# A change to a kernel

A Trainium2 kernel in raw Bass. Each change is traced through the code before it is run; then its result is given, and at the end why.

## The inputs

The reference program's inputs, by name, type and shape:

~~~text
x: float32 [16, 64, 512]
ctx_1024: float32 [16, 1601, 512]
L0_xattn_Wq1: float32 [512, 512]
L0_xattn_Wk1: float32 [512, 512]
L0_xattn_Wv1: float32 [512, 512]
L0_xattn_Wq2: float32 [512, 512]
L0_xattn_Wk2: float32 [512, 512]
L0_xattn_Wv2: float32 [512, 512]
L0_xattn_fc1_w: float32 [512, 512]
L0_xattn_fc1_b: float32 [512]
L0_xattn_fc2_w: float32 [512, 512]
L0_xattn_fc2_b: float32 [512]
L0_xattn_ln1_g: float32 [512]
L0_xattn_ln1_b: float32 [512]
L0_xattn_ln2_g: float32 [512]
L0_xattn_ln2_b: float32 [512]
L0_xattn_ln3_g: float32 [512]
L0_xattn_ln3_b: float32 [512]
L0_attn_W_in: float32 [1536, 512]
L0_attn_conv_w: float32 [768, 4]
L0_attn_conv_b: float32 [768]
L0_attn_W_gates: float32 [1536, 768]
L0_attn_b_gates: float32 [1536]
L0_attn_forget_base: float32 [768]
L0_attn_W_out: float32 [512, 768]
L0_ffn_gate_w: float32 [8, 512]
L0_ffn_gate_proj_w: float32 [8, 1024, 512]
L0_ffn_up_proj_w: float32 [8, 1024, 512]
L0_ffn_down_proj_w: float32 [8, 512, 1024]
~~~

## The kernel

This version passes the check below. Parts that the changes do not touch are left out, as marked.

~~~python
from contextlib import ExitStack
import concourse.bass as bass
from concourse import mybir
from concourse.alu_op_type import AluOpType as ALU
ACT = mybir.ActivationFunctionType
AX_X = mybir.AxisListType.X
F32 = mybir.dt.float32
U32 = mybir.dt.uint32
I16 = mybir.dt.int16
P = 128
B, S, D = 16, 64, 512
T = B * S
NT = T // P
DC = D // P
SK = 1601
KT = SK // P
TAIL = SK - KT * P
KB = KT // 4
HID = 768
HC = HID // P
NE, TOPK, FF = 8, 2, 1024
FC = FF // P
CAP = int(1.25 * T / NE)
SLOTS = TOPK * CAP
NS = -(-SLOTS // P)
LAST = SLOTS - (NS - 1) * P
TRASH = NE * SLOTS
EPS = 1e-5
SCALE = float((D // 16) ** -0.5)
NEG = -1e38
CB = 3
ATANH_TERMS = 9
def dense_groups():
    g = [("m1", c) for c in range(DC)]
    g += [("t0", i) for i in range(NT)]
    g += [("gt", c, h) for h in range(2) for c in range(DC)]
    g += [("e", h) for h in range(2)]
    g += [("v", i) for i in range(NT)]
    g += [("len", h) for h in range(2)]
    g += [("m2", c) for c in range(DC)]
    g += [("pt", i) for i in range(NT)]
    g += [("z", i) for i in range(NT)]
    g += [("t1", i) for i in range(NT)]
    g += [("q", c, h) for h in range(2) for c in range(DC)]
    g += [("z2", i) for i in range(NT)]
    g += [("t2", i) for i in range(NT)]
    g += [("f1", c, h) for h in range(2) for c in range(DC)]
    g += [("f2", i) for i in range(NT)]
    g += [("t4", i) for i in range(NT)]
    g += [("xh", c, h) for c in range(HC) for h in range(2)]
    g += [("ga", c, h) for c in range(HC) for h in range(2)]
    g += [("fg", c, h) for c in range(HC) for h in range(2)]
    g += [("ig", c, h) for h in range(2) for c in range(HC)]
    g += [("wo", i) for i in range(NT)]
    g += [("t5", i) for i in range(NT)]
    g += [("lg",), ("rk",)]
    return g
def perceiver_program(nc, a, out):
    with ExitStack() as ctx:
        def sb(name, shape, dt=F32):
            return ctx.enter_context(nc.sbuf_tensor(name, shape, dt))
        def sem(name):
            return ctx.enter_context(nc.semaphore(name))
        ps = ctx.enter_context(nc.psum_tensor("ps", [P, 8, 512], F32))
# ... lines 65 to 67 left out
        def bank(*g):
            return ps[:, group_at[g][0], :]
        def wait_bank_free(pe, *g):
            k, use = group_at[g]
            if use:
                pe.wait_ge(evacuated[k], use)
        def wait_filled(eng, *g):
            eng.wait_ge(filled[group_at[g][0]], group_at[g][1] + 1)
        def wait_evacuated(eng, *g):
            eng.wait_ge(evacuated[group_at[g][0]], group_at[g][1] + 1)
        def signals_filled(ins, *g):
            ins.then_inc(filled[group_at[g][0]], 1)
        def signals_evacuated(ins, *g):
            ins.then_inc(evacuated[group_at[g][0]], 1)
        xr = sb("xr", [P, NT, D])
        hr = sb("hr", [P, NT, D])
        hT = sb("hT", [P, DC, T])
        ident = sb("ident", [P, P])
# ... lines 86 to 90 left out
        ones = sb("ones", [P, P])
# ... lines 92 to 121 left out
        s_cnt = sb("s_cnt", [S, CB, 8])
        BIG = 34920
        big = sb("big", [P, BIG])
        def at(off, *shape):
            n = 1
            for x in shape:
                n *= x
            assert off + n <= BIG, (off, shape)
            v = big[:, off:off + n]
            if len(shape) == 2:
                v = v.rearrange("p (a b) -> p a b", b=shape[1])
            return v
        wq1T, wk1T, m1 = at(6656, DC, D), at(8704, DC, D), at(10752, DC, D)
        wq2T, wk2T, gT = at(12800, DC, D), at(14848, DC, D), at(16896, DC, T)
        wv1, sP, m2, vv = at(20992, DC, D), at(23040, NT, P), at(24064, DC, D), at(26112, NT, D)
        ne, pad, sT = at(6656, NT, P), at(7680, NT, P), at(16896, NT, P)
        zeros = at(33316, D)
        CW = (KT + 1) * D
        cbuf = [at(j * CW, KT + 1, D) for j in range(CB)]
        cT = [hT[:, :, 0:512], hT[:, :, 512:1024]]
        qT = at(19968, DC, T)
        es = [at(24064 + j * SK, SK) for j in range(CB)]
        pts = at(28867, KT + 1, S)
        qs = [at(29699 + j * 256, DC, S) for j in range(CB)]
        kidx, wv2, kpad = at(30467, 801).bitcast(I16), at(31268, DC, D), at(33316, SK)
        fc1, fc2, f1T = at(6656, DC, D), at(8704, DC, D), at(24064, DC, T)
        wga, win, alp = at(0, HC, 2 * HID), at(13312, DC, 2 * HID), at(13312, HC, T)
        xhc, gel = at(19456, HC, T), at(25600, HC, T)
        bet = [at(9216 + c * T, T) if c < 4 else at(31744 + (c - 4) * T, T) for c in range(HC)]
        wout = hT[:].rearrange("p c t -> p (c t)")[:, 0:HC * D].rearrange("p (c d) -> p c d", d=D)
# ... lines 152 to 154 left out
        EW = 2 * DC * FF + FC * D
        wg = [at(j * EW, DC, FF) for j in range(2)]
        wu = [at(j * EW + DC * FF, DC, FF) for j in range(2)]
        wd = [at(j * EW + 2 * DC * FF, FC, D) for j in range(2)]
        hid = [at(2 * EW + j * FC * SLOTS, FC, SLOTS) for j in range(2)]
        ye = [at(29696 + j * NS * D, NS, D) for j in range(2)]
        yg = [at(32768 + j * 2 * D, TOPK, D) for j in range(2)]
        xe = [hflat[:, j * NS * D:(j + 1) * NS * D].rearrange("p (s d) -> p s d", d=D) for j in range(2)]
        htf = hT[:].rearrange("p c t -> p (c t)")
        xeT = [htf[:, j * DC * SLOTS:(j + 1) * DC * SLOTS].rearrange("p (c s) -> p c s", s=SLOTS)
               for j in range(2)]
        sg = [htf[:, 2560 + j * SLOTS:2560 + (j + 1) * SLOTS] for j in range(2)]
        xs = nc.dram_tensor("xs", (TRASH + TOPK * T, D), F32, kind="Internal").ap()
        ys = nc.dram_tensor("ys", (TRASH, D), F32, kind="Internal").ap()
        x_in = [sem(f"x_in{j}") for j in range(4)]
        consts_in, lnw_in, wq1_in, wq2_in, wv1_in = map(sem, ("consts_in", "lnw_in", "wq1_in", "wq2_in", "wv1_in"))
        wv2_in, fc_in, win_in, wga_in, wout_in = map(sem, ("wv2_in", "fc_in", "win_in", "wga_in", "wout_in"))
# ... lines 172 to 176 left out
        ctx_in = [sem(f"ctx_in{j}") for j in range(CB)]
        q_ready, tp_done, tp_act, tp_dve, e_done, e_evac = map(
            sem, ("q_ready", "tp_done", "tp_act", "tp_dve", "e_done", "e_evac"))
        cnt_ne, cnt_done, len_done, sm_step, exp_done = map(sem, ("cnt_ne", "cnt_done", "len_done", "sm_step", "exp_done"))
        pt_done, pt_evac, o_done, o_evac = map(sem, ("pt_done", "pt_evac", "o_done", "o_evac"))
# ... lines 182 to 194 left out
        LAC_STEPS = 2 + 3 + 2 + 2 * (ATANH_TERMS - 2) + 4
        block = ctx.enter_context(nc.Block())
        @block.sync
        def _(sp):
            def load(dst, src, signal):
                sp.dma_start(dst, src).then_inc(signal, 16)
            def weights(dst, src, signal):
                load(dst, src.rearrange("(c p) n -> p c n", p=P), signal)
# ... lines 203 to 219 left out
            def load_context(n, j):
                rows = a["ctx"][bass.ds(n, 1), :, :].rearrange("o k d -> (o k) d")
                load(cbuf[j][:, 0:KT, :], rows[0:KT * P, :].rearrange("(p k) d -> p k d", k=KT), ctx_in[j])
                load(cbuf[j][0:TAIL, KT, :], rows[KT * P:SK, :], ctx_in[j])
            load_context(0, 0)
            for h in range(2):
                for c in range(DC):
                    wait_evacuated(sp, "q", c, h)
            load_context(1, 1)
            load_context(2, 2)
            with sp.Fori(0, 4) as i:
                for j in range(CB):
                    sp.wait_ge(o_done, i * CB + (j + 1))
                    load_context(i * CB + (CB + j), j)
            sp.wait_ge(o_done, 13)
            load_context(15, 0)
            sp.wait_ge(o_done, 14)
            weights(fc1, a["fc1_w"], fc_in)
            weights(fc2, a["fc2_w"], fc_in)
            sp.wait_ge(o_done, 15)
            weights(win, a["w_inT"], win_in)
            for i in range(NT):
                wait_filled(sp, "f2", i)
            weights(wga, a["w_gatesT"], wga_in)
            for c in range(HC):
                for h in range(2):
                    wait_filled(sp, "ga", c, h)
            weights(wout, a["w_outT"], wout_in)
            def load_expert(n, j):
                one = a["w_gate"][bass.ds(n, 1), :, :].rearrange("o d f -> (o d) f")
                weights(wg[j], one, wgu_in[j])
                one = a["w_up"][bass.ds(n, 1), :, :].rearrange("o d f -> (o d) f")
                weights(wu[j], one, wgu_in[j])
            def load_down(n, j):
                one = a["w_down"][bass.ds(n, 1), :, :].rearrange("o f d -> (o f) d")
                weights(wd[j], one, wd_in[j])
            def load_rows(n, j):
                rows = xs[bass.ds(n * SLOTS, SLOTS), :]
                load(xe[j][:, 0:NS - 1, :], rows[0:(NS - 1) * P, :].rearrange("(s p) d -> p s d", p=P), xe_in[j])
                load(xe[j][0:LAST, NS - 1, :], rows[(NS - 1) * P:SLOTS, :], xe_in[j])
            for c in range(HC):
                for h in range(2):
                    wait_filled(sp, "ig", c, h)
            load_expert(0, 0)
            sp.wait_ge(gated, 2 * HC)
            load_down(0, 0)
            load_expert(1, 1)
            load_down(1, 1)
            sp.wait_ge(scattered, 16 * NT * TOPK)
            load_rows(0, 0)
            load_rows(1, 1)
# ... lines 271 to 284 left out
        def _(pe):
            def product(g, cols, pairs):
                wait_bank_free(pe, *g)
                for k, (lhsT, rhs) in enumerate(pairs):
                    mm = nc.tensor.matmul(bank(*g)[:, 0:cols], lhsT, rhs, start=(k == 0), stop=(k == len(pairs) - 1))
                signals_filled(mm, *g)
            def transpose_rows(g, rows):
                wait_bank_free(pe, *g)
                for c in range(DC):
                    mm = nc.tensor.transpose(bank(*g)[:, c * P:(c + 1) * P], rows[:, c * P:(c + 1) * P], ident[:])
                signals_filled(mm, *g)
            def tok(i):
                return slice(i * P, (i + 1) * P)
            def half(h):
                return slice(h * 512, (h + 1) * 512)
# ... lines 300 to 352 left out
            def transpose_block(n, j, kb, first=False):
                if kb == 0:
                    pe.wait_ge(ctx_in[j], n["ctx"])
                if kb == KB:
                    pe.wait_ge(tp_act, n["n"] * 6 + 5)
                    for d in range(DC):
                        mm = nc.tensor.transpose(ps[:, 0, d * TAIL:(d + 1) * TAIL],
                                                 cbuf[j][0:TAIL, KT, d * P:(d + 1) * P], ident[0:TAIL, 0:TAIL])
                    mm.then_inc(tp_done, 1)
                    return
                for d in range(DC):
                    if d < 2 and not (first and kb == 0):
                        pe.wait_ge(tp_act, n["n"] * 6 + (2 * kb - 1 + d))
                        if d == 0 and kb == 0:
                            pe.wait_ge(tp_dve, n["n"] * 7)
                    if d >= 2 and not (first and kb == 0):
                        pe.wait_ge(tp_dve, n["n"] * 7 + (2 * kb - 1 + d - 2 - (1 if kb == 0 else 0)))
                    for t in range(4):
                        mm = nc.tensor.transpose(ps[:, d, t * P:(t + 1) * P],
                                                 cbuf[j][:, 4 * kb + t, d * P:(d + 1) * P], ident[:])
                    mm.then_inc(tp_done, 1)
            def scores(n, j, kb, first=False):
                if kb == 0:
                    pe.wait_ge(q_ready, n["n"] + 1)
                if kb == KB:
                    pe.wait_ge(tp_dve, n["n"] * 7 + 7)
                else:
                    pe.wait_ge(tp_act, n["n"] * 6 + (2 * kb + 2))
                    pe.wait_ge(tp_dve, n["n"] * 7 + (2 * kb + 2))
                if not (first and kb < 2):
                    pe.wait_ge(e_evac, n["n"] * 4 + (kb - 1))
                w = TAIL if kb == KB else 512
                for d in range(DC):
                    mm = nc.tensor.matmul(ps[0:S, 4 + kb % 2, 0:w], qs[j][:, d, :], cT[kb % 2][:, d, 0:w],
                                          start=(d == 0), stop=(d == DC - 1))
                mm.then_inc(e_done, 1)
            def spread_length(n, j, first=False):
                pe.wait_ge(cnt_done, n["n"] + 1)
                if not first:
                    pe.wait_ge(o_evac, n["n"])
                nc.tensor.matmul(ps[0:S, 7, 256:257], ones[0:1, 0:S], s_cnt[0:1, j, 0:1],
                                 start=True, stop=True).then_inc(len_done, 1)
            def values(b, j):
                pe.wait_ge(sm_step, b["n"] * 9 + 9)
                for t in range(KT + 1):
                    if t == 8:
                        mm.then_inc(pt_done, 1)
                        pe.wait_ge(pt_evac, b["n"] * 3 + 1)
                    m = P if t < KT else TAIL
                    dst, src = ps[0:m, 6, (t % 8) * S:(t % 8 + 1) * S], es[j][0:S, t * P:t * P + m]
                    if t % 8 == 0:
                        mm = nc.tensor.matmul(dst, src, ident[0:S, 0:S], start=True, stop=True)
                    else:
                        mm = nc.tensor.transpose(dst, src, ident[0:S, 0:S])
                mm.then_inc(pt_done, 1)
                pe.wait_ge(pt_evac, b["n"] * 3 + 3)
                for d in range(DC):
                    for t in range(KT + 1):
                        m = P if t < KT else TAIL
                        mm = nc.tensor.matmul(ps[:, 7, d * S:(d + 1) * S], cbuf[j][0:m, t, d * P:(d + 1) * P],
                                              pts[0:m, t, :], start=(t == 0), stop=(t == KT))
                mm.then_inc(o_done, 1)
            def step(n, b, jn, jb, first=False, last=False):
                if not last:
                    transpose_block(n, jn, 0, first)
                    for kb in range(1, KB + 1):
                        transpose_block(n, jn, kb, first)
                        scores(n, jn, kb - 1, first)
                    scores(n, jn, KB, first)
                if not first:
                    values(b, jb)
                if not last:
                    spread_length(n, jn, first)
            def count(n, ctx):
                return {"n": n, "ctx": ctx}
            step(count(0, 32), None, 0, None, first=True)
            with pe.Fori(0, (B - 1) // CB) as i:
                for j in range(CB):
                    jn = (j + 1) % CB
                    step(count(i * CB + (j + 1), i * 32 + (64 if jn == 0 else 32)), count(i * CB + j, None), jn, j)
            step(None, count(B - 1, None), None, 0, last=True)
            pe.wait_ge(wv2_in, 16)
            pe.wait_ge(o_evac, B)
            for i in range(NT):
                product(("z2", i), 512, [(qT[:, d, tok(i)], wv2[:, d, :]) for d in range(DC)])
# ... lines 438 to 485 left out
            W = TOPK * NE
# ... lines 487 to 492 left out
            def slots(s):
                return P if s < NS - 1 else LAST
# ... lines 495 to 531 left out
            def nth(n, half):
                return {"n": n, "half": half}
# ... lines 534 to 542 left out
        def _(act):
            def copy_out(dst, src_bank, g):
                wait_filled(act, *g)
                signals_evacuated(nc.scalar.copy(dst, src_bank), *g)
            def transposed_out(name, i):
                copy_out(hT[:, :, i * P:(i + 1) * P], bank(name, i).rearrange("p (c t) -> p c t", t=P), (name, i))
# ... lines 549 to 572 left out
            def block_out(n, kb, first=False):
                if not (first and kb < 2):
                    act.wait_ge(e_done, n * 4 + (kb - 1))
                for d in range(2):
                    act.wait_ge(tp_done, n * 13 + (4 * kb + d + 1))
                    nc.scalar.copy(cT[kb % 2][:, d, :], ps[:, d, :]).then_inc(tp_act, 1)
            def scores_out(n, j, kb):
                act.wait_ge(e_done, n * 4 + (kb + 1))
                w = TAIL if kb == KB else 512
                nc.scalar.copy(es[j][0:S, kb * 512:kb * 512 + w], ps[0:S, 4 + kb % 2, 0:w]).then_inc(e_evac, 1)
            def probabilities(b, j):
                act.wait_ge(sm_step, b * 9 + 6)
                nc.scalar.activation(es[j][0:S, :], es[j][0:S, :], ACT.Exp, bias=s_cnt[:, j, 5:6], scale=SCALE,
                                     accum_out=s_cnt[:, j, 6:7]).then_inc(exp_done, 1)
            def step(n, b, jn, jb, first=False, last=False):
                if not last:
                    block_out(n, 0, first)
                    block_out(n, 1, first)
                    scores_out(n, jn, 0)
                if not first:
                    probabilities(b, jb)
                if not last:
                    block_out(n, 2)
                    for kb in range(1, KB + 1):
                        scores_out(n, jn, kb)
            step(0, None, 0, None, first=True)
            with act.Fori(0, (B - 1) // CB) as i:
                for j in range(CB):
                    step(i * CB + (j + 1), i * CB + j, (j + 1) % CB, j)
            step(None, B - 1, None, 0, last=True)
            for i in range(NT):
                transposed_out("t2", i)
            for h in range(2):
                for c in range(DC):
                    wait_filled(act, "f1", c, h)
                    signals_evacuated(nc.scalar.activation(f1T[:, c, h * 512:(h + 1) * 512], bank("f1", c, h),
                                                           ACT.Relu, bias=fc1b[:, c:c + 1]), "f1", c, h)
# ... lines 610 to 648 left out
            def silus(n, first=False):
                for f in range(FC):
                    act.wait_ge(gu_done, n * (2 * FC) + (2 * f + 1))
                    if not (first and f < 2):
                        act.wait_ge(hid_done, n * FC + (f - 1))
                    nc.scalar.activation(sg[f % 2], ps[:, f % 2, 0:SLOTS], ACT.Silu).then_inc(silu_done, 1)
            def slots_out(n, j, s):
                m = P if s < NS - 1 else LAST
                act.wait_ge(xt_done, n * NS + (s + 1))
                nc.scalar.copy(xeT[j][:, :, s * P:s * P + m],
                               ps[:, 7, 0:DC * m].rearrange("p (c m) -> p c m", m=m)).then_inc(xt_evac, 1)
# ... lines 660 to 675 left out
        def _(dve):
            V = nc.vector
            def norm_stats(L, i, src):
                n = L * NT + i + 1
                V.bn_stats(stats[:, i, :], src).then_inc(ln_stats, 1)
                dve.wait_ge(ln_stats, n)
                V.bn_aggr(mv[:, i, :], stats[:, i, :]).then_inc(ln_mv, 1)
            def norm_apply(L, i, src):
                dve.wait_ge(ln_rstd, L * NT + i + 1)
                V.tensor_scalar(hr[:, i, :], src, mv[:, i, 0:1], rstd[:, i:i + 1],
                                ALU.subtract, ALU.mult).then_inc(ln_norm, 1)
            def bc(col):
                return col.unsqueeze(2).to_broadcast([P, 4, P])
            def mask4(m):
                return m[:].unsqueeze(1).to_broadcast([P, 4, P])
# ... lines 691 to 699 left out
            def chained(ins):
                steps[0] += 1
                ins.then_inc(sa_step, 1)
                dve.wait_ge(sa_step, steps[0])
# ... lines 704 to 729 left out
            def residual(name, i, into):
                wait_filled(dve, name, i)
                ins = V.tensor_tensor(into, into, bank(name, i), ALU.add)
                signals_evacuated(ins, name, i)
                wait_evacuated(dve, name, i)
# ... lines 735 to 741 left out
            def block_out(n, kb, first=False):
                if not (first and kb < 2):
                    dve.wait_ge(e_done, n * 4 + (kb - 1))
                if kb == KB:
                    dve.wait_ge(tp_done, n * 13 + 13)
                    V.tensor_copy(cT[kb % 2][:, :, 0:TAIL],
                                  ps[:, 0, 0:DC * TAIL].rearrange("p (c t) -> p c t", t=TAIL)).then_inc(tp_dve, 1)
                    return
                for d in range(2, DC):
                    dve.wait_ge(tp_done, n * 13 + (4 * kb + d + 1))
                    V.tensor_copy(cT[kb % 2][:, d, :], ps[:, d, :]).then_inc(tp_dve, 1)
            def count_keys(n, j):
                dve.wait_ge(e_evac, n * 4 + 4)
                V.tensor_scalar(kpad[0:1, :], es[j][0:1, :], 0.0, None, ALU.not_equal,
                                ALU.add, accum_out=s_cnt[0:1, j, 0:1]).then_inc(cnt_done, 1)
            def shift(b, j):
                c = s_cnt
                dve.wait_ge(len_done, b + 1)
                V.tensor_copy(c[:, j, 1:2], ps[0:S, 7, 256:257]).then_inc(sm_step, 1)
                dve.wait_ge(sm_step, b * 9 + 1)
                V.reciprocal(c[:, j, 2:3], c[:, j, 1:2]).then_inc(sm_step, 1)
                V.tensor_scalar(kpad[0:S, :], kidx[0:S, 0:SK], c[:, j, 1:2], NEG, ALU.is_ge, ALU.mult).then_inc(sm_step, 1)
                dve.wait_ge(sm_step, b * 9 + 3)
                V.tensor_tensor(c[:, j, 3:4], c[:, j, 1:2], c[:, j, 2:3], ALU.mult).then_inc(sm_step, 1)
            def shift_max(b, j):
                c = s_cnt
                V.tensor_tensor_reduce(es[j][0:S, :], es[j][0:S, :], kpad[0:S, :], 1.0, -3e38, ALU.add, ALU.max,
                                       c[:, j, 4:5]).then_inc(sm_step, 1)
                dve.wait_ge(sm_step, b * 9 + 5)
                V.tensor_scalar(c[:, j, 5:6], c[:, j, 4:5], -SCALE, None, ALU.mult).then_inc(sm_step, 1)
            def normalise(b, j):
                c = s_cnt
                dve.wait_ge(exp_done, b + 1)
                V.reciprocal(c[:, j, 7:8], c[:, j, 6:7]).then_inc(sm_step, 1)
                dve.wait_ge(sm_step, b * 9 + 7)
                V.tensor_tensor(c[:, j, 7:8], c[:, j, 7:8], c[:, j, 3:4], ALU.mult).then_inc(sm_step, 1)
                dve.wait_ge(sm_step, b * 9 + 8)
                V.tensor_scalar(es[j][0:S, :], es[j][0:S, :], c[:, j, 7:8], None, ALU.mult).then_inc(sm_step, 1)
            def values_out(b, j):
                dve.wait_ge(pt_done, b * 2 + 1)
                V.tensor_copy(pts[:, 0:8, :], ps[:, 6, :].rearrange("p (t q) -> p t q", q=S)).then_inc(pt_evac, 1)
                dve.wait_ge(pt_done, b * 2 + 2)
                V.tensor_copy(pts[:, 8:KT, :], ps[:, 6, 0:(KT - 8) * S].rearrange("p (t q) -> p t q", q=S))\
                    .then_inc(pt_evac, 1)
                V.tensor_copy(pts[0:TAIL, KT, :], ps[0:TAIL, 6, (KT - 8) * S:(KT - 7) * S]).then_inc(pt_evac, 1)
                dve.wait_ge(o_done, b + 1)
                V.tensor_copy(qT[:, :, bass.ds(b * S, S)],
                              ps[:, 7, 0:DC * S].rearrange("p (c q) -> p c q", q=S)).then_inc(o_evac, 1)
            def step(n, b, jn, jb, first=False, last=False):
                if not last:
                    block_out(n, 0, first)
                if not first:
                    shift(b, jb)
                if not last:
                    block_out(n, 1, first)
                if not first:
                    shift_max(b, jb)
                if not last:
                    block_out(n, 2)
                    block_out(n, KB)
                if not first:
                    normalise(b, jb)
                    values_out(b, jb)
                if not last:
                    count_keys(n, jn)
            step(0, None, 0, None, first=True)
            with dve.Fori(0, (B - 1) // CB) as i:
                for j in range(CB):
                    step(i * CB + (j + 1), i * CB + j, (j + 1) % CB, j)
            step(None, B - 1, None, 0, last=True)
# ... lines 812 to 819 left out
            def lac_chained(ins):
                lsteps[0] += 1
                ins.then_inc(lac_step, 1)
                dve.wait_ge(lac_step, lsteps[0])
# ... lines 824 to 899 left out
            def rt_chained(ins):
                rsteps[0] += 1
                ins.then_inc(rt_step, 1)
                dve.wait_ge(rt_step, rsteps[0])
            def over_e(col, n=NT):
                return col.unsqueeze(2).to_broadcast([P, n, NE])
# ... lines 906 to 966 left out
        def _(pool):
            G = nc.gpsimd
# ... lines 969 to 975 left out
            def norm_scale(L, i):
                n = L * NT + i + 1
                pool.wait_ge(ln_mv, n)
                G.tensor_scalar(veps[:, i:i + 1], mv[:, i, 1:2], EPS, None, ALU.add).then_inc(ln_veps, 1)
                pool.wait_ge(ln_veps, n)
                G.tensor_tensor(rstd[:, i:i + 1], veps[:, i:i + 1], consts[:, 0:1], ALU.pow).then_inc(ln_rstd, 1)
# ... lines 982 to 987 left out
            def norms(L, gained):
                for i in range(NT):
                    norm_scale(L, i)
                    if gained and i:
                        gain_and_bias(L, i - 1)
                if gained:
                    gain_and_bias(L, NT - 1)
# ... lines 995 to 997 left out
            for h in range(2):
                for c in range(DC):
                    wait_evacuated(pool, "q", c, h)
            def queries(n, j):
                G.tensor_copy(qs[j], qT[:, :, bass.ds(n * S, S)]).then_inc(q_ready, 1)
            for j in range(CB):
                queries(j, j)
            with pool.Fori(0, (B - 1) // CB - 1) as i:
                for j in range(CB):
                    pool.wait_ge(e_done, i * (4 * CB) + (4 * j + 4))
                    queries(i * CB + (CB + j), j)
            pool.wait_ge(e_done, 4 * (B - CB))
            queries(B - 1, 0)
# ... lines 1011 to 1039 left out
_OUT = "out"
def kernel(**inputs):
# ... lines 1042 to 1046 left out
    def cols(w, n):
        return np.ascontiguousarray(w.reshape(n, P).T)
    rows, keys = np.arange(P)[:, None], np.arange(P)[None, :]
# ... lines 1050 to 1052 left out
    kidx = np.concatenate([(np.arange(P)[None, :] * KT + np.arange(KT)[:, None]).reshape(-1), np.arange(KT * P, SK)])
# ... lines 1054 to 1076 left out
    a = {k: nc.dram_tensor("in_" + k, x.shape, mybir.dt.from_np(x.dtype), kind="ExternalInput").ap() for k, x in arrays.items()}
    out = nc.dram_tensor(_OUT, (T, D), F32, kind="ExternalOutput").ap()
# ... lines 1079 to 1082 left out
~~~

## The check

Each version is built for the chip and then run in the instruction-level simulator with its race detector on. The run must end, and the outputs must be finite and agree with the reference within bounds. A version can fail by a data race, a semaphore race, a deadlock, NaN or inf, wrong values, a read of memory that it has not written, or a refusal by the build. The simulator fills memory that was never written with NaN and refuses most reads of bytes that still belong to an earlier tile.

## Change 1, to the kernel above

~~~diff
--- before.py
+++ after.py
@@ -6,6 +6,7 @@
 AX_X = mybir.AxisListType.X
 F32 = mybir.dt.float32
 U32 = mybir.dt.uint32
+F32R = mybir.dt.float32r
 I16 = mybir.dt.int16
 P = 128
 B, S, D = 16, 64, 512
@@ -28,7 +29,7 @@
 EPS = 1e-5
 SCALE = float((D // 16) ** -0.5)
 NEG = -1e38
-CB = 3
+CB = 2
 ATANH_TERMS = 9
 def dense_groups():
     g = [("m1", c) for c in range(DC)]
@@ -79,9 +80,11 @@
             ins.then_inc(filled[group_at[g][0]], 1)
         def signals_evacuated(ins, *g):
             ins.then_inc(evacuated[group_at[g][0]], 1)
+        BIG = 39272
+        base = -(-nc.sbuf_base // 32) * 32
+        big = sb("big", [P, BIG])
         xr = sb("xr", [P, NT, D])
         hr = sb("hr", [P, NT, D])
-        hT = sb("hT", [P, DC, T])
         ident = sb("ident", [P, P])
         own = sb("own", [P, P])
         cmask = sb("cmask", [P, P])
@@ -120,8 +123,6 @@
         scat = sb("scat", [P, NT * TOPK], U32)
         gath = sb("gath", [P, NT * TOPK], U32)
         s_cnt = sb("s_cnt", [S, CB, 8])
-        BIG = 34920
-        big = sb("big", [P, BIG])
         def at(off, *shape):
             n = 1
             for x in shape:
@@ -131,39 +132,47 @@
             if len(shape) == 2:
                 v = v.rearrange("p (a b) -> p a b", b=shape[1])
             return v
+        def rounded(name, off, *shape):
+            n = 1
+            for x in shape:
+                n *= x
+            assert off + n <= BIG, (off, shape)
+            return nc.alloc_sbuf_tensor_at(name, [P, *shape], F32R, offset=base + 4 * off)
+        HT = 34920
+        hT = at(HT, DC, T)
         wq1T, wk1T, m1 = at(6656, DC, D), at(8704, DC, D), at(10752, DC, D)
-        wq2T, wk2T, gT = at(12800, DC, D), at(14848, DC, D), at(16896, DC, T)
-        wv1, sP, m2, vv = at(20992, DC, D), at(23040, NT, P), at(24064, DC, D), at(26112, NT, D)
-        ne, pad, sT = at(6656, NT, P), at(7680, NT, P), at(16896, NT, P)
-        zeros = at(33316, D)
+        wq2T, wk2T, gT = at(12800, DC, D), at(14848, DC, D), at(27712, DC, T)
+        wv1, sP, m2, vv = at(31808, DC, D), at(33856, NT, P), at(21504, DC, D), at(17408, NT, D)
+        ne, pad, sT = at(6656, NT, P), at(7680, NT, P), at(8704, NT, P)
+        zeros = at(24300, D)
         CW = (KT + 1) * D
         cbuf = [at(j * CW, KT + 1, D) for j in range(CB)]
-        cT = [hT[:, :, 0:512], hT[:, :, 512:1024]]
-        qT = at(19968, DC, T)
-        es = [at(24064 + j * SK, SK) for j in range(CB)]
-        pts = at(28867, KT + 1, S)
-        qs = [at(29699 + j * 256, DC, S) for j in range(CB)]
-        kidx, wv2, kpad = at(30467, 801).bitcast(I16), at(31268, DC, D), at(33316, SK)
-        fc1, fc2, f1T = at(6656, DC, D), at(8704, DC, D), at(24064, DC, T)
-        wga, win, alp = at(0, HC, 2 * HID), at(13312, DC, 2 * HID), at(13312, HC, T)
-        xhc, gel = at(19456, HC, T), at(25600, HC, T)
-        bet = [at(9216 + c * T, T) if c < 4 else at(31744 + (c - 4) * T, T) for c in range(HC)]
-        wout = hT[:].rearrange("p c t -> p (c t)")[:, 0:HC * D].rearrange("p (c d) -> p c d", d=D)
+        qT = at(13312, DC, T)
+        es = [at(17408 + j * (SK + 1), SK) for j in range(CB)]
+        pts = at(20612, KT + 1, S)
+        qs = [rounded(f"qs{j}", 21448 + j * DC * P, DC, P) for j in range(CB)]
+        qf = at(39016, DC, S)
+        osb = at(22472, D)
+        kpad, kidx, wv2 = at(23240, SK), at(24848, 801).bitcast(I16), at(25656, DC, D)
+        cT = [[rounded(f"cT{j}{part}", (HT, 27712)[j] + part * DC * 512, DC, 512) for part in range(2)]
+              for j in range(2)]
+        fc1, fc2, f1T = at(0, DC, D), at(2048, DC, D), at(17408, DC, T)
+        wout, wga, win, alp = at(0, HC, D), at(4096, HC, 2 * HID), at(27712, DC, 2 * HID), at(27712, HC, T)
+        xhc, gel = at(13312, HC, T), at(19456, HC, T)
+        bet = [at(o, T) for o in (25600, 26624, 33856, HT, HT + 1024, HT + 2048)]
         hflat = hr[:].rearrange("p i d -> p (i d)")
         raw = [hflat[:, j * T:(j + 1) * T] for j in range(2)]
         sgi = [hflat[:, 2 * T + j * 512:2 * T + (j + 1) * 512] for j in range(2)]
         EW = 2 * DC * FF + FC * D
-        wg = [at(j * EW, DC, FF) for j in range(2)]
-        wu = [at(j * EW + DC * FF, DC, FF) for j in range(2)]
-        wd = [at(j * EW + 2 * DC * FF, FC, D) for j in range(2)]
-        hid = [at(2 * EW + j * FC * SLOTS, FC, SLOTS) for j in range(2)]
-        ye = [at(29696 + j * NS * D, NS, D) for j in range(2)]
+        wg = [at(3072 + j * EW, DC, FF) for j in range(2)]
+        wu = [at(3072 + j * EW + DC * FF, DC, FF) for j in range(2)]
+        wd = [at(3072 + j * EW + 2 * DC * FF, FC, D) for j in range(2)]
+        hid = [at(27648 + j * FC * SLOTS, FC, SLOTS) for j in range(2)]
+        ye = [at(j * NS * D, NS, D) for j in range(2)]
         yg = [at(32768 + j * 2 * D, TOPK, D) for j in range(2)]
         xe = [hflat[:, j * NS * D:(j + 1) * NS * D].rearrange("p (s d) -> p s d", d=D) for j in range(2)]
-        htf = hT[:].rearrange("p c t -> p (c t)")
-        xeT = [htf[:, j * DC * SLOTS:(j + 1) * DC * SLOTS].rearrange("p (c s) -> p c s", s=SLOTS)
-               for j in range(2)]
-        sg = [htf[:, 2560 + j * SLOTS:2560 + (j + 1) * SLOTS] for j in range(2)]
+        xeT = [at(HT + j * DC * SLOTS, DC, SLOTS) for j in range(2)]
+        sg = [at(HT + 2560 + j * SLOTS, SLOTS) for j in range(2)]
         xs = nc.dram_tensor("xs", (TRASH + TOPK * T, D), F32, kind="Internal").ap()
         ys = nc.dram_tensor("ys", (TRASH, D), F32, kind="Internal").ap()
         x_in = [sem(f"x_in{j}") for j in range(4)]
@@ -174,11 +183,12 @@
             sem, ("ln_stats", "ln_mv", "ln_veps", "ln_rstd", "ln_norm", "ln_gain", "ln_out"))
         res_sum, res_half = sem("res_sum"), sem("res_half")
         sa_step, sa_cnt, sa_shift, sa_exp, sa_prob = map(sem, ("sa_step", "sa_cnt", "sa_shift", "sa_exp", "sa_prob"))
-        ctx_in = [sem(f"ctx_in{j}") for j in range(CB)]
-        q_ready, tp_done, tp_act, tp_dve, e_done, e_evac = map(
-            sem, ("q_ready", "tp_done", "tp_act", "tp_dve", "e_done", "e_evac"))
+        ctx_in = [[sem(f"ctx_in{j}_{kb}") for kb in range(KB + 1)] for j in range(CB)]
+        q_high, q_ready, tp_done, tp_high, tp_low, e_done, e_high, e_evac = map(
+            sem, ("q_high", "q_ready", "tp_done", "tp_high", "tp_low", "e_done", "e_high", "e_evac"))
         cnt_ne, cnt_done, len_done, sm_step, exp_done = map(sem, ("cnt_ne", "cnt_done", "len_done", "sm_step", "exp_done"))
-        pt_done, pt_evac, o_done, o_evac = map(sem, ("pt_done", "pt_evac", "o_done", "o_evac"))
+        pt_done, pt_evac, pv_done, o_copied, o_done, o_evac = map(
+            sem, ("pt_done", "pt_evac", "pv_done", "o_copied", "o_done", "o_evac"))
         conv_step, conv_done, lac_step, lac_done = map(sem, ("conv_step", "conv_done", "lac_step", "lac_done"))
         alpha_done, square_done, alpha_reset, beta_done = map(sem, ("alpha_done", "square_done", "alpha_reset", "beta_done"))
         rec_step, gated = sem("rec_step"), sem("gated")
@@ -217,33 +227,34 @@
             weights(wk2T, a["wk2T"], wq2_in)
             load(lnw[:], a["lnw"].partition_broadcast(P), lnw_in)
             weights(wv2, a["wv2"], wv2_in)
-            def load_context(n, j):
+            def load_context(n, j, kb):
                 rows = a["ctx"][bass.ds(n, 1), :, :].rearrange("o k d -> (o k) d")
-                load(cbuf[j][:, 0:KT, :], rows[0:KT * P, :].rearrange("(p k) d -> p k d", k=KT), ctx_in[j])
-                load(cbuf[j][0:TAIL, KT, :], rows[KT * P:SK, :], ctx_in[j])
-            load_context(0, 0)
+                if kb == KB:
+                    load(cbuf[j][0:TAIL, KT, :], rows[KT * P:SK, :], ctx_in[j][kb])
+                else:
+                    load(cbuf[j][:, 4 * kb:4 * kb + 4, :],
+                         rows[0:KT * P, :].rearrange("(p k) d -> p k d", k=KT)[:, 4 * kb:4 * kb + 4, :], ctx_in[j][kb])
+            for kb in range(KB + 1):
+                load_context(0, 0, kb)
             for h in range(2):
                 for c in range(DC):
                     wait_evacuated(sp, "q", c, h)
-            load_context(1, 1)
-            load_context(2, 2)
-            with sp.Fori(0, 4) as i:
+            for kb in range(KB + 1):
+                load_context(1, 1, kb)
+            with sp.Fori(0, B // CB - 1) as i:
                 for j in range(CB):
-                    sp.wait_ge(o_done, i * CB + (j + 1))
-                    load_context(i * CB + (CB + j), j)
-            sp.wait_ge(o_done, 13)
-            load_context(15, 0)
-            sp.wait_ge(o_done, 14)
+                    for kb in range(KB + 1):
+                        sp.wait_ge(pv_done, i * (CB * (KB + 1)) + (j * (KB + 1) + kb + 1))
+                        load_context(i * CB + (CB + j), j, kb)
+            sp.wait_ge(pv_done, (B - 1) * (KB + 1))
             weights(fc1, a["fc1_w"], fc_in)
             weights(fc2, a["fc2_w"], fc_in)
-            sp.wait_ge(o_done, 15)
+            sp.wait_ge(e_done, B * (KB + 1))
             weights(win, a["w_inT"], win_in)
+            sp.wait_ge(pv_done, B * (KB + 1))
+            weights(wga, a["w_gatesT"], wga_in)
             for i in range(NT):
                 wait_filled(sp, "f2", i)
-            weights(wga, a["w_gatesT"], wga_in)
-            for c in range(HC):
-                for h in range(2):
-                    wait_filled(sp, "ga", c, h)
             weights(wout, a["w_outT"], wout_in)
             def load_expert(n, j):
                 one = a["w_gate"][bass.ds(n, 1), :, :].rearrange("o d f -> (o d) f")
@@ -263,6 +274,8 @@
             load_expert(0, 0)
             sp.wait_ge(gated, 2 * HC)
             load_down(0, 0)
+            for i in range(NT):
+                wait_filled(sp, "wo", i)
             load_expert(1, 1)
             load_down(1, 1)
             sp.wait_ge(scattered, 16 * NT * TOPK)
@@ -350,54 +363,46 @@
             for h in range(2):
                 for c in range(DC):
                     wait_evacuated(pe, "q", c, h)
-            def transpose_block(n, j, kb, first=False):
-                if kb == 0:
-                    pe.wait_ge(ctx_in[j], n["ctx"])
+            def transpose_block(n, landed, j, kb, first=False):
+                pe.wait_ge(ctx_in[j][kb], landed)
                 if kb == KB:
-                    pe.wait_ge(tp_act, n["n"] * 6 + 5)
+                    pe.wait_ge(tp_low, n * 13 + 9)
                     for d in range(DC):
                         mm = nc.tensor.transpose(ps[:, 0, d * TAIL:(d + 1) * TAIL],
                                                  cbuf[j][0:TAIL, KT, d * P:(d + 1) * P], ident[0:TAIL, 0:TAIL])
                     mm.then_inc(tp_done, 1)
                     return
                 for d in range(DC):
-                    if d < 2 and not (first and kb == 0):
-                        pe.wait_ge(tp_act, n["n"] * 6 + (2 * kb - 1 + d))
-                        if d == 0 and kb == 0:
-                            pe.wait_ge(tp_dve, n["n"] * 7)
-                    if d >= 2 and not (first and kb == 0):
-                        pe.wait_ge(tp_dve, n["n"] * 7 + (2 * kb - 1 + d - 2 - (1 if kb == 0 else 0)))
+                    if kb:
+                        pe.wait_ge(tp_low, n * 13 + (4 * kb - 3 + d))
+                    elif d == 0 and not first:
+                        pe.wait_ge(tp_low, n * 13)
                     for t in range(4):
                         mm = nc.tensor.transpose(ps[:, d, t * P:(t + 1) * P],
                                                  cbuf[j][:, 4 * kb + t, d * P:(d + 1) * P], ident[:])
                     mm.then_inc(tp_done, 1)
             def scores(n, j, kb, first=False):
                 if kb == 0:
-                    pe.wait_ge(q_ready, n["n"] + 1)
-                if kb == KB:
-                    pe.wait_ge(tp_dve, n["n"] * 7 + 7)
-                else:
-                    pe.wait_ge(tp_act, n["n"] * 6 + (2 * kb + 2))
-                    pe.wait_ge(tp_dve, n["n"] * 7 + (2 * kb + 2))
+                    pe.wait_ge(q_ready, n + 1)
+                pe.wait_ge(tp_low, n * 13 + min(4 * kb + 4, 13))
                 if not (first and kb < 2):
-                    pe.wait_ge(e_evac, n["n"] * 4 + (kb - 1))
-                w = TAIL if kb == KB else 512
+                    pe.wait_ge(e_evac, n * 4 + (kb - 1))
+                w = TAIL + 1 if kb == KB else 512
                 for d in range(DC):
-                    mm = nc.tensor.matmul(ps[0:S, 4 + kb % 2, 0:w], qs[j][:, d, :], cT[kb % 2][:, d, 0:w],
-                                          start=(d == 0), stop=(d == DC - 1))
+                    for part in range(2):
+                        mm = nc.tensor.matmul(ps[:, 4 + kb % 2, 0:w], qs[j][:, d, :], cT[kb % 2][part][:, d, 0:w],
+                                              start=(d == 0 and part == 0), stop=(d == DC - 1 and part == 1))
                 mm.then_inc(e_done, 1)
-            def spread_length(n, j, first=False):
-                pe.wait_ge(cnt_done, n["n"] + 1)
-                if not first:
-                    pe.wait_ge(o_evac, n["n"])
-                nc.tensor.matmul(ps[0:S, 7, 256:257], ones[0:1, 0:S], s_cnt[0:1, j, 0:1],
+            def spread_length(n, j):
+                pe.wait_ge(cnt_done, n + 1)
+                nc.tensor.matmul(ps[0:S, 6, 256:257], ones[0:1, 0:S], s_cnt[0:1, j, 0:1],
                                  start=True, stop=True).then_inc(len_done, 1)
             def values(b, j):
-                pe.wait_ge(sm_step, b["n"] * 9 + 9)
+                pe.wait_ge(sm_step, b * 9 + 9)
                 for t in range(KT + 1):
                     if t == 8:
                         mm.then_inc(pt_done, 1)
-                        pe.wait_ge(pt_evac, b["n"] * 3 + 1)
+                        pe.wait_ge(pt_evac, b * 3 + 1)
                     m = P if t < KT else TAIL
                     dst, src = ps[0:m, 6, (t % 8) * S:(t % 8 + 1) * S], es[j][0:S, t * P:t * P + m]
                     if t % 8 == 0:
@@ -405,32 +410,42 @@
                     else:
                         mm = nc.tensor.transpose(dst, src, ident[0:S, 0:S])
                 mm.then_inc(pt_done, 1)
-                pe.wait_ge(pt_evac, b["n"] * 3 + 3)
+                for t in range(KT + 1):
+                    if t == 8:
+                        pe.wait_ge(pt_evac, b * 3 + 3)
+                    m = P if t < KT else TAIL
+                    mm = nc.tensor.matmul(ps[0:S, 7, :], pts[0:m, t, :], cbuf[j][0:m, t, :],
+                                          start=(t == 0), stop=(t == KT))
+                    if t % 4 == 3 or t == KT:
+                        mm.then_inc(pv_done, 1)
+            def transpose_output(b):
+                pe.wait_ge(o_copied, b + 1)
                 for d in range(DC):
-                    for t in range(KT + 1):
-                        m = P if t < KT else TAIL
-                        mm = nc.tensor.matmul(ps[:, 7, d * S:(d + 1) * S], cbuf[j][0:m, t, d * P:(d + 1) * P],
-                                              pts[0:m, t, :], start=(t == 0), stop=(t == KT))
+                    dst, src = ps[:, 6, d * S:(d + 1) * S], osb[0:S, d * P:(d + 1) * P]
+                    if d == 0:
+                        mm = nc.tensor.matmul(dst, src, ident[0:S, 0:S], start=True, stop=True)
+                    else:
+                        mm = nc.tensor.transpose(dst, src, ident[0:S, 0:S])
                 mm.then_inc(o_done, 1)
-            def step(n, b, jn, jb, first=False, last=False):
+            def step(n, landed, b, jn, jb, first=False, last=False):
                 if not last:
-                    transpose_block(n, jn, 0, first)
+                    transpose_block(n, landed, jn, 0, first)
                     for kb in range(1, KB + 1):
-                        transpose_block(n, jn, kb, first)
+                        transpose_block(n, landed, jn, kb, first)
                         scores(n, jn, kb - 1, first)
                     scores(n, jn, KB, first)
                 if not first:
                     values(b, jb)
                 if not last:
-                    spread_length(n, jn, first)
-            def count(n, ctx):
-                return {"n": n, "ctx": ctx}
-            step(count(0, 32), None, 0, None, first=True)
-            with pe.Fori(0, (B - 1) // CB) as i:
-                for j in range(CB):
-                    jn = (j + 1) % CB
-                    step(count(i * CB + (j + 1), i * 32 + (64 if jn == 0 else 32)), count(i * CB + j, None), jn, j)
-            step(None, count(B - 1, None), None, 0, last=True)
+                    spread_length(n, jn)
+                if not first:
+                    transpose_output(b)
+            step(0, 16, None, 0, None, first=True)
+            with pe.Fori(0, B // CB - 1) as i:
+                step(i * CB + 1, i * 16 + 16, i * CB, 1, 0)
+                step(i * CB + 2, i * 16 + 32, i * CB + 1, 0, 1)
+            step(B - 1, 16 * (B // CB), B - 2, 1, 0)
+            step(None, None, B - 1, None, 1, last=True)
             pe.wait_ge(wv2_in, 16)
             pe.wait_ge(o_evac, B)
             for i in range(NT):
@@ -573,13 +588,18 @@
             def block_out(n, kb, first=False):
                 if not (first and kb < 2):
                     act.wait_ge(e_done, n * 4 + (kb - 1))
-                for d in range(2):
+                if kb == KB:
+                    act.wait_ge(tp_done, n * 13 + 13)
+                    nc.scalar.copy(cT[kb % 2][0][:, :, 0:TAIL],
+                                   ps[:, 0, 0:DC * TAIL].rearrange("p (c t) -> p c t", t=TAIL)).then_inc(tp_high, 1)
+                    return
+                for d in range(DC):
                     act.wait_ge(tp_done, n * 13 + (4 * kb + d + 1))
-                    nc.scalar.copy(cT[kb % 2][:, d, :], ps[:, d, :]).then_inc(tp_act, 1)
-            def scores_out(n, j, kb):
+                    nc.scalar.copy(cT[kb % 2][0][:, d, :], ps[:, d, :]).then_inc(tp_high, 1)
+            def scores_high(n, j, kb):
                 act.wait_ge(e_done, n * 4 + (kb + 1))
                 w = TAIL if kb == KB else 512
-                nc.scalar.copy(es[j][0:S, kb * 512:kb * 512 + w], ps[0:S, 4 + kb % 2, 0:w]).then_inc(e_evac, 1)
+                nc.scalar.copy(es[j][0:S, kb * 512:kb * 512 + w], ps[S:P, 4 + kb % 2, 0:w]).then_inc(e_high, 1)
             def probabilities(b, j):
                 act.wait_ge(sm_step, b * 9 + 6)
                 nc.scalar.activation(es[j][0:S, :], es[j][0:S, :], ACT.Exp, bias=s_cnt[:, j, 5:6], scale=SCALE,
@@ -588,18 +608,24 @@
                 if not last:
                     block_out(n, 0, first)
                     block_out(n, 1, first)
-                    scores_out(n, jn, 0)
+                    scores_high(n, jn, 0)
                 if not first:
                     probabilities(b, jb)
                 if not last:
                     block_out(n, 2)
-                    for kb in range(1, KB + 1):
-                        scores_out(n, jn, kb)
+                    scores_high(n, jn, 1)
+                    block_out(n, KB)
+                    scores_high(n, jn, 2)
+                    scores_high(n, jn, 3)
+                if not first:
+                    act.wait_ge(pv_done, b * (KB + 1) + (KB + 1))
+                    nc.scalar.copy(osb[0:S, :], ps[0:S, 7, :]).then_inc(o_copied, 1)
             step(0, None, 0, None, first=True)
-            with act.Fori(0, (B - 1) // CB) as i:
-                for j in range(CB):
-                    step(i * CB + (j + 1), i * CB + j, (j + 1) % CB, j)
-            step(None, B - 1, None, 0, last=True)
+            with act.Fori(0, B // CB - 1) as i:
+                step(i * CB + 1, i * CB, 1, 0)
+                step(i * CB + 2, i * CB + 1, 0, 1)
+            step(B - 1, B - 2, 1, 0)
+            step(None, B - 1, None, 1, last=True)
             for i in range(NT):
                 transposed_out("t2", i)
             for h in range(2):
@@ -739,17 +765,23 @@
                     norm_apply(1, i - 1, hr[:, i - 1, :])
             norm_apply(1, NT - 1, hr[:, NT - 1, :])
             dve.wait_ge(xs_zeroed, 16)
-            def block_out(n, kb, first=False):
-                if not (first and kb < 2):
-                    dve.wait_ge(e_done, n * 4 + (kb - 1))
+            def block_out(n, kb):
                 if kb == KB:
-                    dve.wait_ge(tp_done, n * 13 + 13)
-                    V.tensor_copy(cT[kb % 2][:, :, 0:TAIL],
-                                  ps[:, 0, 0:DC * TAIL].rearrange("p (c t) -> p c t", t=TAIL)).then_inc(tp_dve, 1)
+                    dve.wait_ge(tp_high, n * 13 + 13)
+                    V.tensor_tensor(cT[kb % 2][1][:, :, 0:TAIL],
+                                    ps[:, 0, 0:DC * TAIL].rearrange("p (c t) -> p c t", t=TAIL),
+                                    cT[kb % 2][0][:, :, 0:TAIL].bitcast(F32), ALU.subtract).then_inc(tp_low, 1)
                     return
-                for d in range(2, DC):
-                    dve.wait_ge(tp_done, n * 13 + (4 * kb + d + 1))
-                    V.tensor_copy(cT[kb % 2][:, d, :], ps[:, d, :]).then_inc(tp_dve, 1)
+                for d in range(DC):
+                    dve.wait_ge(tp_high, n * 13 + (4 * kb + d + 1))
+                    V.tensor_tensor(cT[kb % 2][1][:, d, :], ps[:, d, :], cT[kb % 2][0][:, d, :].bitcast(F32),
+                                    ALU.subtract).then_inc(tp_low, 1)
+            def scores_out(n, j, kb):
+                dve.wait_ge(e_high, n * 4 + (kb + 1))
+                w = TAIL if kb == KB else 512
+                cols = slice(kb * 512, kb * 512 + w)
+                V.tensor_tensor(es[j][0:S, cols], es[j][0:S, cols], ps[0:S, 4 + kb % 2, 0:w], ALU.add)\
+                    .then_inc(e_evac, 1)
             def count_keys(n, j):
                 dve.wait_ge(e_evac, n * 4 + 4)
                 V.tensor_scalar(kpad[0:1, :], es[j][0:1, :], 0.0, None, ALU.not_equal,
@@ -757,7 +789,7 @@
             def shift(b, j):
                 c = s_cnt
                 dve.wait_ge(len_done, b + 1)
-                V.tensor_copy(c[:, j, 1:2], ps[0:S, 7, 256:257]).then_inc(sm_step, 1)
+                V.tensor_copy(c[:, j, 1:2], ps[0:S, 6, 256:257]).then_inc(sm_step, 1)
                 dve.wait_ge(sm_step, b * 9 + 1)
                 V.reciprocal(c[:, j, 2:3], c[:, j, 1:2]).then_inc(sm_step, 1)
                 V.tensor_scalar(kpad[0:S, :], kidx[0:S, 0:SK], c[:, j, 1:2], NEG, ALU.is_ge, ALU.mult).then_inc(sm_step, 1)
@@ -784,31 +816,41 @@
                 V.tensor_copy(pts[:, 8:KT, :], ps[:, 6, 0:(KT - 8) * S].rearrange("p (t q) -> p t q", q=S))\
                     .then_inc(pt_evac, 1)
                 V.tensor_copy(pts[0:TAIL, KT, :], ps[0:TAIL, 6, (KT - 8) * S:(KT - 7) * S]).then_inc(pt_evac, 1)
+            def output_out(b):
                 dve.wait_ge(o_done, b + 1)
                 V.tensor_copy(qT[:, :, bass.ds(b * S, S)],
-                              ps[:, 7, 0:DC * S].rearrange("p (c q) -> p c q", q=S)).then_inc(o_evac, 1)
+                              ps[:, 6, 0:DC * S].rearrange("p (c q) -> p c q", q=S)).then_inc(o_evac, 1)
             def step(n, b, jn, jb, first=False, last=False):
                 if not last:
-                    block_out(n, 0, first)
+                    block_out(n, 0)
                 if not first:
                     shift(b, jb)
                 if not last:
-                    block_out(n, 1, first)
+                    block_out(n, 1)
+                    scores_out(n, jn, 0)
                 if not first:
                     shift_max(b, jb)
                 if not last:
                     block_out(n, 2)
+                    scores_out(n, jn, 1)
                     block_out(n, KB)
+                    scores_out(n, jn, 2)
                 if not first:
                     normalise(b, jb)
+                if not last:
+                    scores_out(n, jn, 3)
+                if not first:
                     values_out(b, jb)
                 if not last:
                     count_keys(n, jn)
+                if not first:
+                    output_out(b)
             step(0, None, 0, None, first=True)
-            with dve.Fori(0, (B - 1) // CB) as i:
-                for j in range(CB):
-                    step(i * CB + (j + 1), i * CB + j, (j + 1) % CB, j)
-            step(None, B - 1, None, 0, last=True)
+            with dve.Fori(0, B // CB - 1) as i:
+                step(i * CB + 1, i * CB, 1, 0)
+                step(i * CB + 2, i * CB + 1, 0, 1)
+            step(B - 1, B - 2, 1, 0)
+            step(None, B - 1, None, 1, last=True)
             dve.wait_ge(lnw_in, 16)
             for i in range(NT):
                 residual("z2", i, hr[:, i, :])
@@ -999,15 +1041,18 @@
                 for c in range(DC):
                     wait_evacuated(pool, "q", c, h)
             def queries(n, j):
-                G.tensor_copy(qs[j], qT[:, :, bass.ds(n * S, S)]).then_inc(q_ready, 1)
+                G.tensor_copy(qf, qT[:, :, bass.ds(n * S, S)]).then_inc(q_high, 1)
+                pool.wait_ge(q_high, n * 2 + 1)
+                G.tensor_tensor(qs[j][:, :, 0:S], qf, ones[:, 0:S].unsqueeze(1).to_broadcast([P, DC, S]),
+                                ALU.mult).then_inc(q_high, 1)
+                pool.wait_ge(q_high, n * 2 + 2)
+                G.tensor_tensor(qs[j][:, :, S:P], qf, qs[j][:, :, 0:S].bitcast(F32), ALU.subtract).then_inc(q_ready, 1)
             for j in range(CB):
                 queries(j, j)
-            with pool.Fori(0, (B - 1) // CB - 1) as i:
+            with pool.Fori(0, B // CB - 1) as i:
                 for j in range(CB):
                     pool.wait_ge(e_done, i * (4 * CB) + (4 * j + 4))
                     queries(i * CB + (CB + j), j)
-            pool.wait_ge(e_done, 4 * (B - CB))
-            queries(B - 1, 0)
             norms(2, True)
             norms(3, True)
             norms(4, False)
~~~

### Trace

1. The diff in order.
- CB goes from 3 to 2, and F32R is added.
- `big` grows to 39272 words and moves first. hT becomes a view at 34920. `rounded` places F32R tensors over big.
- All offsets move. qf and osb are new. cT is now [buffer][part], and qs holds 128 columns.
- ctx_in is per (j, kb). tp_act/tp_dve become tp_high/tp_low. q_high, e_high, pv_done and o_copied are new.
- SP loads context by block, and wga, wout and expert 1 are re-gated.
- PE: F32R scores in banks 4/5, length and output transposes in bank 6, values in bank 7.
- ACT writes the high part and copies rows 64:128. DVE writes the low part and adds the scores. Pool splits the queries.

2. Space. Big adds 4352 words (17408 B), and hT's own 16384 B disappear, as do 32 B of s_cnt. Growth is 992 B per partition, and the total cannot be formed from the printed lines. `base` is nc.sbuf_base rounded to 32 just before `big` is allocated, so the aliases coincide if big starts there. Nothing printed contradicts this.

3. Attention map (TAIL=65, KT=12, KB=3):
- cbuf 0..6656 and 6656..13312; qT ..17408
- es 17408..19009 and 19010..20611; pts 20612..21444
- qs 21448..22472; osb ..22984
- kpad 23240..24841; kidx 24848..25649; wv2 25656..27704
- cT[1] 27712..31808; cT[0] 34920..39016; qf 39016..39272

These do not overlap, and the last ends at BIG.

4. Do early tenants collide? vv is 17408..21504, m2 ..23552, zeros 24300..24812, gT 27712..31808, wv1 ..33856, sP ..34880. kidx and wv2 have no early co-tenant. zeros lies under kpad, and DVE does `wait_ge(xs_zeroed, 16)` before count_keys first writes kpad. sT covers wk1T, whose product m1 is the first group. cbuf[1], qs and cT are written only after the "q" evacuations, awaited by SP, Pool and PE; ACT follows PE through tp_done.

5. Context counts. n=0 waits for 16 on ctx_in[0][kb]; loop i=0 gives n=1 16 and n=2 32; i=3 gives n=7 64; i=6 gives n=13 112 and n=14 128. The last step, n=15, waits 16*8=128, the eighth load into j=1. Each semaphore has one load in flight. The reload of item i*2+2+j awaits pv_done i*8+j*4+kb+1. values increments at t=3, 7, 11, 12, so block kb has been consumed, and its earlier transposes too, since the Trainium skill's TensorE page says MATMULs complete in program order.

6. Are banks 0..3 protected? ACT copies bank d after tp_done, DVE reads it after tp_high, and PE rewrites it after tp_low. For kb=1, d=0 that is 13n+1; for kb=2, d=3 it is 13n+8; the tail awaits 13n+9, which is block 2's bank 0. The next item waits for 13(n+1), covering all four banks. ACT and DVE never read one bank quadrant together here.

7. cT reuse: ACT awaits e_done 4n+kb-1, the scores of kb-2. For n=1, kb=0 that is 3, the previous kb=2; kb=1 gives 4. DVE dropped its own e_done wait, but tp_high follows ACT's. The high part's old reader on DVE finished before tp_low, hence before those scores. Closed.

8. Does `w = TAIL + 1` read unwritten bytes? Scores with kb=3 read cT[1], columns 0..65. Column 65 was written by block 1 in both parts of the same item. The result column is never copied, since both evacuations use TAIL. Finite and unused.

9. Score arithmetic: rows 0..63 hold qhigh·(high+low), rows 64..127 qlow·(high+low). ACT moves ps[64:128] into es[0:64], and DVE adds ps[0:64] after e_high. The result restores the full product. Each DVE instruction has one PSUM input, and Pool touches only SBUF. Zero context rows give exact zeros in both parts, so count_keys keeps its meaning. Both matmul operands are F32R, written under that dtype by ACT, DVE or Pool. The Trainium skill does not say more about F32R operands.

10. PE reuse of banks 4/5 awaits e_evac 4n+kb-1, DVE's add, which itself followed ACT's read. es[j] was last read by values(n-2), earlier on PE than scores(n), and ACT waits e_done. s_cnt's two slots follow the same chain.

11. Bank 6. values(b) awaits sm_step 9b+9, after DVE's shift read of column 256. The transposes are evacuated by pt_evac 3b+3, awaited before t=8, so spread_length meets no DVE reader. transpose_output then writes columns 0:256. Does its `start=True` damage column 256? The skill's PSUM page says first_mm clears bits over the bank and not data, and the length matmul does not accumulate further. shift reads it intact. Output_out precedes the next step's normalise on DVE's strict FIFO, so the next values write comes later.

12. Bank 7 is filled by pv(b); ACT waits pv_done 4b+4, copies osb and signals o_copied. PE's transpose_output(b) awaits that before pv(b+1). ACT's next osb write waits pv(b+1), behind the transpose that read osb. pts is rewritten only after pt_done of the next item, behind the old pv.

13. Deadlock over one middle step, n=2, b=1. PE: t0, t1, s0, t2, s1, t3, s2, s3, values, length, output. ACT: block0, block1, high0, exp, block2, high1, block3, high2, high3, osb. DVE: block0, shift, block1, out0, shift_max, block2, out1, block3, out2, normalise, out3, values_out, count, output_out. s2 needs out0 and s3 needs out1, both earlier on DVE. exp needs shift_max, which follows only out0. count_keys needs only out3, so the length wait is met; o_copied needs pv and high3. The last step drops block work consistently. No cycle.

14. Pool: q_high reaches 2n+1 and 2n+2, and both read-after-write pairs wait. Can query 1's copy overwrite qf while query 0's subtraction still reads it? No wait on q_ready separates them. The Trainium skill's GPSIMD page says a core starts instruction N+1 after finishing its share of N, and core k serves the same 16 partitions of both. This is write-after-read on each core's own partitions, so it is ordered. qs[j] reuse awaits e_done 8i+4j+4, all scores of the item two earlier.

15. Later phases. fc1 and fc2 (0..4096) await pv_done 60: item 14 left cbuf[0]. win (27712..33856) awaits e_done 64, freeing cT[1]. wga (4096..13312) awaits pv_done 64. wout (0..3072) overwrites fc1/fc2 after every f2 is filled. xhc and gel cover f1T, but their sources follow f2 on PE.

16. Experts: slot 0 gate/up 3072..11264 loads after ig, leaving wout; down 11264..15360 follows gated and covers dead wga and xhc. Slot 1, 15360..27648, covers gel, so `wait_filled(sp, "wo", i)` is needed and added. hid ends at 32768, where yg begins. ye covers wout, written after wo. bet[3..5] lie on hT; their writing lines are left out, so their order against the ga reads is not shown.

17. Weighing: the riskiest new access is the length in bank 6, rewritten around by transpose_output; it closes by shift's read before `pe.wait_ge(sm_step, b * 9 + 9)` and by data surviving first_mm. Residual risk is builder rules for the aliased F32R tensors, bet's hidden order and the qf reuse. No printed line leads to a failure, so a pass is forecast.

Verdict before the run: it passes the check (chance of passing: 80 in 100).

### Result

The version failed with a data race.

~~~text
RaceCondition: Single-core race (core 0)
WRITE(big) without proper synchronization with prior op READ(big) which is Pool instruction #60, but this WRITE is only synchronized with Pool instructions through #59.
Prior Instruction I-5056 :  PL TensorTensor wait:S[q_high]>=2 out=[dt.float32r@qs0_49_set+64:[[512, 128], [128, 4], [1, 64]]] in=[dt.float32@big_set+39016:[[39272, 128], [1, 256]], dt.float32@qs0_49_set:[[512, 128], [128, 4], [1, 64]]] op=AluOpType.subtract  update:S[q_ready]++1
Current Instruction I-5057 :  PL TensorCopy out=[dt.float32@big_set+39016:[[39272, 128], [1, 256]]] in=[dt.float32@big_set+13376:[[39272, 128], [1024, 4], [1, 64]]]  update:S[q_high]++1
~~~

## Trying a fix

The message sets two Pool instructions against each other. The prior one, I-5056, is the subtraction of query 0: it reads `qf` (big at 39016) and `qs0`, and updates `q_ready`. The current one, I-5057, is the copy of query 1 (source 13376 = 13312 + 64) into the same `qf`. Its order reaches Pool instruction #59, proved by `q_high` at 2, while the reader is #60. The change's single `qf` brings this about: `queries` waits on both `q_high` steps but never on `q_ready` before the next copy. Step 14 saw the pair and trusted core order, which the check does not accept as synchronisation. A repair must order each subtraction before the next copy. A wait for `n + 1` at the end of `queries` covers both unrolled and looped calls.

~~~diff
--- before.py
+++ after.py
@@ -1048,4 +1048,5 @@
                 pool.wait_ge(q_high, n * 2 + 2)
                 G.tensor_tensor(qs[j][:, :, S:P], qf, qs[j][:, :, 0:S].bitcast(F32), ALU.subtract).then_inc(q_ready, 1)
+                pool.wait_ge(q_ready, n + 1)
             for j in range(CB):
                 queries(j, j)
~~~

Query n leaves `q_ready` at n + 1, so Pool waits for its own subtraction before any later copy into `qf`. That increment depends on no later instruction, hence no new deadlock, and no storage or count changes. PE's waits on `q_ready` keep their meaning, with later increments ordered after the counted ones. The run stopped early in attention, so the risk is a second fault behind it: the F32R arithmetic, bank 6 or a left-out late phase. A pass is favoured. Chance of passing: 76 in 100.

The patched version passed the check.

The run confirms that a Pool wait on `q_ready` closes the reported pair and that no fault hid behind it in this check; the patched version was not run on a chip. The patch cures the fault that the check found, keeping the single `qf` and the F32R split. It gives up any overlap of a query's subtraction with the next copy. After query 15 no copy into `qf` follows, so that wait is more than the fault needs. By the order of the cores told below, a chip would not need the wait at all. The try's "A repair must order each subtraction before the next copy" was too strong. By the printed waits, a `qf` for each slot `j` would serve too, because the loop's `e_done` wait orders each copy behind the subtraction two queries earlier.

## Why change 1 failed

By the message, the detector wants a write synchronised with a prior read even where both are Pool instructions. Before the change `queries` had no scratch: one copy into its own `qs[j]`, reused behind `e_done`.

On a chip, all the operands start at partition 0 and cover 128 partitions. The Trainium skill's GPSIMD page says a core starts the next instruction when it finishes its share of the last. So each core overwrites only what it has already read, and only the checker objects.

The trace in hindsight. Step 14 went wrong. It asked the right question, noted that no wait on `q_ready` separates the two instructions, and then closed it with "so it is ordered". That holds for the cores of the chip, but the check runs a race detector, and the step assumed that the detector accepts the per-core order.

The printed code gave a hint: between a Pool instruction and the one that reads its result it puts a wait, such as `pool.wait_ge(ln_veps, n)`, and the new code itself waits on `q_high` twice. The write after a read had none.

The loop had the same gap. For query 2, `pool.wait_ge(e_done, i * (4 * CB) + (4 * j + 4))` asks for 4, which covers query 0's `q_ready` but not query 1's subtract. The wait in the patched version stands inside `queries` and so covers the loop too.

Step 17 kept the reuse of `qf` as a residual risk, yet forecast a pass. Its sentence "No printed line leads to a failure" was false: the printed lines of `queries` and its first loop lead to this one.

Two smaller sentences were wrong without bearing on the race. Step 1's "All offsets move" is false: `wq1T`, `wk1T`, `m1` and `yg`, among others, keep theirs. The last sentence of step 9 is too broad, because the DMA page has a rule for a float32r source and destination.

To carry over. When a change adds a scratch buffer shared by successive calls on one Pool queue, check that a wait or an explicit drain orders the next write behind the last read. The race detector asked for that order although both instructions run on Pool.
